# A change to a kernel

A Trainium2 kernel in Tile for eight cores. Each change is traced through the code before it is run; then its result is given, and at the end why.

## The inputs

From the reference program:

~~~python
kernel_name = 'mk_perceiver_d1_seqx_r2_588161'
~~~

The reference program's inputs, by name, type and shape, before any split over the cores:

~~~text
x: bfloat16 [1, 512, 512]
ctx_1024: bfloat16 [1, 8192, 512]
L0_xattn_Wq: bfloat16 [512, 512]
L0_xattn_bq: bfloat16 [512]
L0_xattn_Wk: bfloat16 [512, 512]
L0_xattn_bk: bfloat16 [512]
L0_xattn_Wv: bfloat16 [512, 512]
L0_xattn_bv: bfloat16 [512]
L0_xattn_Wo: bfloat16 [512, 512]
L0_xattn_bo: bfloat16 [512]
L0_attn_w_qkv: bfloat16 [512, 1536]
L0_attn_proj_matrix: bfloat16 [16, 32, 128]
L0_attn_w_out: bfloat16 [512, 512]
L0_attn_b_out: bfloat16 [512]
L0_ffn_W1: bfloat16 [2048, 512]
L0_ffn_b1: bfloat16 [2048]
L0_ffn_W2: bfloat16 [512, 2048]
L0_ffn_b2: bfloat16 [512]
~~~

## The kernel

This version passes the check below.

~~~python
from concourse import mybir
import concourse.bass as bass
from concourse.masks import make_identity
BF = mybir.dt.bfloat16
F32 = mybir.dt.float32
AF = mybir.ActivationFunctionType
ALU = mybir.AluOpType
AX = mybir.AxisListType
MAGIC = 12582912.0
GROUPS = [list(range(8))]
AXES = ("core_a", "core_b", "hbm")
def input_shard_spec():
    return {
        "x": (None, AXES, None),
        "ctx_1024": (None, AXES, None),
        "L0_attn_proj_matrix": (AXES, None, None),
        "L0_ffn_W1": (AXES, None),
        "L0_ffn_W2": (None, AXES),
    }
def kernel(tc, ins, outs):
    nc = tc.nc
    ins = {k: v[:] for k, v in ins.items()}
    x = ins["x"][0]
    ctx = ins["ctx_1024"][0]
    out = outs[0][0]
    SCALE = 1.0 / (32.0 ** 0.5)
    LAG = 18
    RANGE = 1e15
    PE, DVE = mybir.EngineType.PE, mybir.EngineType.DVE
    def gather(dst, src, pattern, mode="repeat", stream=None):
        with tc.collective(replica_groups=GROUPS, shared_outs=[dst], sems=1, stream=stream) as cc:
            (recv,) = cc.sems
            inc = cc.remote_dma_broadcast_einops(dst, src, remote_sem=recv, **{mode: pattern})
            cc.wait_inc(recv, inc, acquire=[dst])
    with (
        tc.sbuf_pool(name="const", bufs=1) as cp,
        tc.sbuf_pool(name="work", bufs=1) as wp,
        tc.sbuf_pool(name="small", bufs=3) as sp,
        tc.sbuf_pool(name="probs", bufs=LAG + 2) as pp,
        tc.sbuf_pool(name="xchg", bufs=2) as xp,
        tc.psum_pool(name="ps", bufs=1) as ps,
        tc.manual_schedule(engines={PE, DVE}),
    ):
        rows = lambda t: t.rearrange("(t p) n -> p t n", p=128)
        x_own = cp.tile([64, 512], BF, name="x_own")
        ctx_sb = cp.tile([128, 8, 512], BF, name="ctx_sb", tag="ctx")
        wq = cp.tile([128, 4, 512], BF, name="wq", tag="wq")
        wk = cp.tile([128, 4, 512], BF, name="wk", tag="wk")
        wv = cp.tile([128, 4, 512], BF, name="wv", tag="wv")
        wo = cp.tile([128, 4, 512], BF, name="wo")
        wout = cp.tile([128, 4, 512], BF, name="wout")
        w1 = cp.tile([128, 2, 512], BF, name="w1")
        w2 = cp.tile([128, 4, 256], BF, name="w2")
        wqkv = cp.tile([128, 4, 3, 64], BF, name="wqkv")
        proj = cp.tile([128, 128], BF, name="proj")
        brow = cp.tile([28, 128], BF, name="brow")
        bq_r = cp.tile([1, 512], BF, name="bq_r")
        bo_r = cp.tile([1, 512], BF, name="bo_r")
        bout_r = cp.tile([1, 512], BF, name="bout_r")
        b2b = cp.tile([128, 256], BF, name="b2b")
        dma = nc.sync.dma_start
        dma(out=x_own[:], in_=x)
        dma(out=ctx_sb[:, 0:2, :], in_=rows(ctx[0:256, :]))
        dma(out=wq[:, :, 0:256], in_=rows(ins["L0_xattn_Wq"])[:, :, 0:256])
        dma(out=wk[:, :, 0:256], in_=rows(ins["L0_xattn_Wk"])[:, :, 0:256])
        dma(out=bq_r[:], in_=ins["L0_xattn_bq"].unsqueeze(0))
        for e in range(2):
            dma(out=brow[0:8, 64 * e:64 * e + 64], in_=ins["L0_xattn_bk"].rearrange("(t p) -> t p", p=64))
        dma(out=brow[8:12, :], in_=ins["L0_xattn_bv"].rearrange("(t p) -> t p", p=128))
        dma(out=brow[12:28, :], in_=ins["L0_ffn_b1"].rearrange("(t p) -> t p", p=128))
        for t in range(1, 4):
            dma(out=ctx_sb[:, 2 * t:2 * t + 2, :], in_=rows(ctx[t * 256:(t + 1) * 256, :]))
        dma(out=wv[:], in_=rows(ins["L0_xattn_Wv"]))
        dma(out=wq[:, :, 256:512], in_=rows(ins["L0_xattn_Wq"])[:, :, 256:512])
        dma(out=wk[:, :, 256:512], in_=rows(ins["L0_xattn_Wk"])[:, :, 256:512])
        dma(out=w1[:], in_=rows(ins["L0_ffn_W1"]))
        dma(out=w2[:], in_=rows(ins["L0_ffn_W2"]))
        for k in range(2):
            dma(out=proj[64 * k:64 * k + 64, :], in_=ins["L0_attn_proj_matrix"].rearrange("h d f -> (h d) f"))
        dma(out=wo[:], in_=rows(ins["L0_xattn_Wo"]))
        dma(out=wout[:], in_=rows(ins["L0_attn_w_out"]))
        dma(out=bo_r[:], in_=ins["L0_xattn_bo"].unsqueeze(0))
        dma(out=bout_r[:], in_=ins["L0_attn_b_out"].unsqueeze(0))
        for hf in range(2):
            dma(out=b2b[64 * hf:64 * hf + 64, :],
                in_=ins["L0_ffn_b2"][hf * 256:(hf + 1) * 256].unsqueeze(0).to_broadcast([64, 256]))
        pid = nc.sync.partition_id()
        for k in range(3):
            dma(out=wqkv[:, :, k, :], in_=rows(ins["L0_attn_w_qkv"])[:, :, bass.ds(pid * 64 + k * 512, 64)])
        wsrc = cp.tile([128, 512], BF, name="wsrc")
        nc.vector.memset(wsrc[:], 0.0)
        ident = cp.tile([128, 128], BF, name="ident")
        make_identity(nc, ident[:])
        mhalf = cp.tile([128, 1], F32, name="mhalf")
        nc.gpsimd.memset(mhalf[:], -0.5)
        ones_r = cp.tile([1, 128], BF, name="ones_r")
        nc.gpsimd.memset(ones_r[:], 1.0)
        vt = cp.tile([128, 8, 16, 64], BF, name="vt")
        ones_c = cp.tile([128, 32], BF, name="ones_c")
        nc.gpsimd.memset(ones_c[:], 1.0)
        identf = cp.tile([128, 128], F32, name="identf")
        ident255 = cp.tile([128, 128], F32, name="ident255")
        onesf = cp.tile([128, 128], F32, name="onesf")
        perm = cp.tile([128, 2, 2, 32], BF, name="perm")
        va = cp.tile([128, 4, 2, 33], BF, name="va")
        def late_constants():
            nc.gpsimd.tensor_copy(identf[:], ident[:])
            nc.gpsimd.tensor_scalar(ident255[:], ident[:], 1.0 / 255.0, 0.0, ALU.mult, ALU.add)
            nc.gpsimd.memset(onesf[:], 1.0)
            nc.gpsimd.tensor_copy(perm[:], ident[:].rearrange("p (a n c) -> p n a c", a=2, n=2))
            nc.gpsimd.memset(va[:], 1.0)
        def bank(shape, dt=F32, name="t"):
            return ps.tile(shape, dt, name=name, tag="s", bufs=3)
        warm_t = {}
        def warm(n, cols=512):
            w = warm_t["w"]
            for _ in range(n):
                nc.tensor.matmul(w[:, 0:cols], wsrc[:, 0:128], wsrc[:, 0:cols], start=True, stop=True)
        def layernorm_stats(src):
            P = src.shape[0]
            mv = sp.tile([P, 2], F32, name="mv")
            st = sp.tile([P, 6], F32, name="st")
            nc.vector.bn_stats(st[:], src)
            nc.vector.bn_aggr(mv[:], st[:])
            ve = sp.tile([P, 1], F32, name="ve")
            nc.vector.tensor_scalar(ve[:], mv[:, 1:2], 1e-5, None, ALU.add)
            rs = sp.tile([P, 1], F32, name="rs")
            nc.gpsimd.tensor_tensor(rs[:], ve[:], mhalf[0:P, :], ALU.pow)
            return mv, rs
        def transpose_rows(dst, src):
            tp = bank([128, 4, 64], BF, "tp")
            for d in range(4):
                nc.tensor.transpose(tp[:, d, :], src[:, d * 128:(d + 1) * 128], ident[0:64, 0:64])
            nc.vector.tensor_copy(dst, tp[:])
        warm_t["w"] = bank([128, 512])
        warm(9)
        mv, rs = layernorm_stats(x_own[:])
        xn = wp.tile([64, 512], BF, name="xn", tag="n1")
        nc.vector.tensor_scalar(xn[:], x_own[:], mv[:, 0:1], rs[:, 0:1], ALU.subtract, ALU.mult)
        xnT = cp.tile([128, 4, 64], BF, name="xnT")
        ctxT = cp.tile([128, 4, 2, 4, 128], BF, name="ctxT")
        kT = cp.tile([128, 8, 4, 128], BF, name="kT")
        qTa = cp.tile([128, 2, 8, 64], BF, name="qTa")
        qTb = cp.tile([128, 6, 8, 64], BF, name="qTb")
        q_own = cp.tile([128, 2, 64], BF, name="q_own")
        q_ownb = cp.tile([128, 3, 2, 64], BF, name="q_ownb")
        bcol = cp.tile([128, 28], F32, name="bcol")
        def evac(eng, dst, src, bias=None):
            if eng is nc.vector:
                if bias is None:
                    nc.vector.tensor_copy(dst, src)
                else:
                    nc.vector.tensor_scalar(dst, src, bias, None, ALU.add)
            else:
                nc.scalar.activation(dst, src, AF.Identity, bias=0.0 if bias is None else bias)
        def ctx_transpose(t, tp, eng):
            for d in range(4):
                nc.tensor.transpose(tp[:, d, :], ctx_sb[:, t, d * 128:(d + 1) * 128], ident[:])
            evac(eng, ctxT[:, :, t % 2, t // 2, :], tp[:, 0:4, :])
        def q_first():
            p = ps.tile([128, 2, 64], F32, name="pq", tag="pj")
            for pr in range(2):
                for d in range(-1, 4):
                    for e in range(2):
                        o, c = slice(64 * e, 64 * e + 64), slice(64 * pr, 64 * pr + 64)
                        if d < 0:
                            nc.tensor.matmul(p[o, pr, :], bq_r[:, c], ones_r[:, 0:64], start=True, stop=False)
                        else:
                            nc.tensor.matmul(p[o, pr, :], wq[:, d, c], xnT[:, d, :], start=False, stop=d == 3)
            nc.vector.tensor_copy(q_own[:], p[:])
            gather(qTa[:], q_own[:], "R p g f -> S p g R f")
        bank_of = ["pj"]
        def q_rest():
            p = ps.tile([128, 3, 64], F32, name="pq", tag=bank_of[0])
            for g in range(3):
                for d in range(-1, 4):
                    for e in range(2):
                        o, k = slice(64 * e, 64 * e + 64), 128 * (g + 1) + 64 * e
                        if d < 0:
                            nc.tensor.matmul(p[o, g, :], bq_r[:, k:k + 64], ones_r[:, 0:64], start=True, stop=False)
                        else:
                            nc.tensor.matmul(p[o, g, :], wq[:, d, k:k + 64], xnT[:, d, :], start=False, stop=d == 3)
            for e in range(2):
                for k in range(2):
                    nc.vector.tensor_copy(q_ownb[64 * e:64 * e + 64, :, k, :], p[64 * k:64 * k + 64, :, :])
            gather(qTb[:], q_ownb[:].rearrange("p g k f -> p (g k) f"), "R p g f -> S p g R f")
        def k_proj(pr, k0=0, n=4, tag=None, eng=nc.vector):
            p = ps.tile([128, 512], F32, name="pk", tag=tag or bank_of[0])
            for d in range(4):
                for e in range(2):
                    nc.tensor.matmul(p[64 * e:64 * e + 64, 0:128 * n], wk[:, d, 64 * pr:64 * pr + 64],
                                     ctxT[:, d, e, k0:k0 + n, :].rearrange("p a b -> p (a b)"),
                                     start=d == 0, stop=d == 3)
            evac(eng, kT[:, pr, k0:k0 + n, :].rearrange("p a b -> p (a b)"), p[:, 0:128 * n], bcol[:, pr:pr + 1])
        def v_proj(u, hf):
            p = ps.tile([128, 2, 256], F32, name="pv", tag=bank_of[0])
            for t in range(2):
                for d in range(4):
                    for e in range(2):
                        nc.tensor.matmul(p[64 * e:64 * e + 64, t, :], ctxT[:, d, t, u, 64 * e:64 * e + 64],
                                         wv[:, d, 256 * hf:256 * hf + 256], start=d == 0, stop=d == 3)
            nc.vector.tensor_copy(vt[:, 2 * u:2 * u + 2, 8 * hf:8 * hf + 8, 0:32], p[:].rearrange("p t (h c) -> p t h c", h=8))
        zT = cp.tile([128, 4, 64], BF, name="zT")
        rec = cp.tile([128, 8, 64], F32, name="rec")
        nc.gpsimd.memset(rec[:], 1.0)
        steps = [(pr, kt) for pr in range(8) for kt in range(8)]
        sc_t, pt_t, acc_t, rcv_t, zs_t = {}, {}, {}, {}, {}
        def score4(j):
            pr, kp = j // 4, j % 4
            s = [bank([128, 2, 512], name="s") for _ in range(2)]
            q = (qTa[:, pr] if pr < 2 else qTb[:, pr - 2]).rearrange("p r f -> p (r f)")
            for e in range(2):
                for h in range(2):
                    r = 64 * e + 32 * h
                    nc.tensor.matmul(s[e][:, h, :], kT[r:r + 32, pr, kp, :], q[r:r + 32, :], start=True, stop=True)
            sc_t[2 * j], sc_t[2 * j + 1] = s
        transpose_rows(xnT[:], xn)
        tb = ps.tile([128, 28], BF, name="tb", tag="acc")
        nc.tensor.transpose(tb[:], brow[:], ident[0:28, 0:28])
        q_first()
        nc.vector.tensor_copy(bcol[:], tb[:])
        nc.scalar.copy(vt[:, :, :, 32:64], ones_c[:].unsqueeze(1).unsqueeze(1).to_broadcast([128, 8, 16, 32]))
        for t in range(8):
            tp = ps.tile([128, 4, 128], BF, name="tp", tag="acc") if t == 2 else bank([128, 4, 128], BF, "tp")
            ctx_transpose(t, tp, (nc.vector, nc.scalar)[t % 2])
            if t == 4:
                k_proj(0, 0, 2, "pj")
        score4(0)
        k_proj(0, 2, 2, "acc")
        wscale = cp.tile([128, 2], F32, name="wscale")
        winv = cp.tile([128, 2], F32, name="winv")
        wfull = [cp.tile([128, 8, 1024], BF, name=f"w{i}full") for i in (1, 2)]
        wmx = cp.tile([128, 2], F32, name="wmx")
        def diag(dst, idn, col):
            P = col.shape[0]
            nc.vector.tensor_scalar(dst, idn[0:P, 0:P], col, None, ALU.mult)
        wm = wp.tile([128, 2, 2], F32, name="wm")
        wmg = wp.tile([128, 8, 2, 2], F32, name="wmg")
        dgw = wp.tile([128, 2, 128], F32, name="dgw", tag="dg")
        def weight_absmax(i, h):
            w = (w1, w2)[i]
            a = w.shape[1] // 2
            nc.vector.tensor_reduce(wm[:, i, h:h + 1], w[:, a * h:a * h + a, :], AX.XY, ALU.max, apply_absolute_value=True)
            if i and h:
                gather(wmg[:], wm[:], "R p w h -> S p R w h", stream="w")
        def weight_diag():
            nc.vector.tensor_reduce(wmx[:], wmg[:].rearrange("p r w h -> p w r h"), AX.XY, ALU.max)
            for i in range(2):
                diag(dgw[:, i, :], identf, wmx[:, i:i + 1])
        def weight_scales():
            pm = ps.tile([128, 2, 128], F32, name="pm", tag="pj")
            for i in range(2):
                nc.tensor.matmul(pm[:, i, :], onesf[:], dgw[:, i, :], start=True, stop=True)
            m = sp.tile([128, 2], F32, name="wgm")
            nc.vector.tensor_reduce(m[:], pm[:], AX.X, ALU.max)
            nc.vector.tensor_scalar(wscale[:], m[:], 1.0 / 127.0, 1e-8, ALU.mult, ALU.max)
            nc.vector.reciprocal(winv[:], wscale[:])
            for i, w in enumerate((w1, w2)):
                flat = w[:].rearrange("p a b -> p (a b)")
                q0 = wp.tile([128, 1024], F32, name="q0", tag="f4a")
                nc.gpsimd.tensor_scalar(q0[:], flat, winv[:, i:i + 1], MAGIC, ALU.mult, ALU.add)
                nc.gpsimd.tensor_scalar(flat, q0[:], -MAGIC, 1.0, ALU.add, ALU.mult)
        def weight_clip(i):
            flat = (w1, w2)[i][:].rearrange("p a b -> p (a b)")
            nc.vector.tensor_scalar(flat, flat, 127.0, -127.0, ALU.min, ALU.max)
        wT = [wp.tile([128, 4, 256], BF, name="w1T"), wp.tile([128, 2, 512], BF, name="w2T")]
        def weight_transpose(i, c):
            w = (w1, w2)[i]
            a = w.shape[1]
            tp = ps.tile([128, a, 128], BF, name="tp", tag="pj")
            for t in range(a):
                nc.tensor.transpose(tp[:, t, :], w[:, t, c * 128:(c + 1) * 128], ident[:])
            nc.vector.tensor_copy(wT[i][:, c, :], tp[:].rearrange("p a b -> p (a b)"))
            n = wT[i].shape[2]
            gather(wfull[i][:, :, c * n:(c + 1) * n], wT[i][:, c, :], "R p f -> S p R f", stream="w")
        done = set()
        def probs(i):
            pt = pp.tile([128, 2, 512], BF, name="pt")
            nc.scalar.activation(pt[:], sc_t.pop(i)[:], AF.Exp, scale=SCALE)
            pt_t[i] = pt
        def weigh(i):
            pr, kt = steps[i]
            if kt == 7 and pr >= 5 and f"z{pr - 5}" not in done:
                emit(f"z{pr - 5}")
            if kt == 7 and pr < 7:
                late = 12 if pr < 5 else 8
                work.append((f"z{pr}", 0, 602, now + late, lambda: z_sum(pr)))
                for j in range(2):
                    work.append((f"z{pr}{j}", 0, 604, now + late + 1 + 2 * j, lambda j=j: z_div(pr, j)))
            if kt == 0:
                acc_t[pr] = ps.tile([128, 512], F32, name="acc", tag="acc")
            acc, pt = acc_t[pr], pt_t.pop(i)
            for j in range(2):
                nc.tensor.matmul(acc[64 * j:64 * j + 64, :], vt[:, kt, 2 * pr + j, :], pt[:, j, :],
                                 start=kt == 0, stop=kt == 7)
            if kt == 7:
                busy_dve(598)
                snd = xp.tile([128, 8, 64], BF, name="snd", bufs=3)
                (nc.scalar.copy if pr == 7 else nc.vector.tensor_copy)(snd[:].rearrange("p a b -> p (a b)"), acc_t.pop(pr)[:])
                rcv_t[pr] = xp.tile([128, 8, 64], BF, name="rcv", bufs=5)
                gather(rcv_t[pr][:], snd[:], "R p S f -> S p R f", mode="rearrange")
        def z_sum(pr):
            zs_t[pr] = sp.tile([128, 64], F32, name="zs")
            nc.vector.tensor_reduce(zs_t[pr][:], rcv_t.pop(pr)[:].rearrange("p r f -> p f r"), AX.X, ALU.add)
        def z_div(pr, j):
            g, o, zs, r = pr // 2, 64 * (pr % 2), zs_t[pr], slice(64 * j, 64 * j + 32)
            nc.vector.reciprocal(rec[r, pr, :], zs[64 * j + 32:64 * j + 64, :])
            nc.vector.tensor_tensor(zT[o + 32 * j:o + 32 * j + 32, g, :], zs[r, :], rec[r, pr, :], ALU.mult)
        def z_last():
            rcv = rcv_t.pop(7)
            zp = bank([128, 64], F32, "zp")
            for r in range(8):
                nc.tensor.matmul(zp[:], perm[:].rearrange("p n a c -> p (n a c)"), rcv[:, r, :], start=r == 0, stop=r == 7)
            nc.vector.reciprocal(rec[0:64, 7, :], zp[64:128, :])
            nc.vector.tensor_tensor(zT[64:128, 3, :], zp[0:64, :], rec[0:64, 7, :], ALU.mult)
        work = [("Q1", 700, 1060, 3, q_rest), ("const", 0, 0, 0, late_constants)]
        for t in range(4):
            work.append((f"V{t}0", 1052, 598, (1, 2, 4, 5)[t], lambda t=t: v_proj(t, 0)))
            work.append((f"V{t}1", 1052, 598, 27 + 3 * t, lambda t=t: v_proj(t, 1)))
        for p in range(1, 8):
            work.append((f"K{p}", 1052, 658, (0, 0, 7, 17, 25, 33, 41, 49)[p], lambda p=p: k_proj(p, 0, 4)))
        work += [(f"wm{k}", 0, 602, 13 + 2 * k, lambda k=k: weight_absmax(k // 2, k % 2)) for k in range(4)]
        work += [("wdg", 0, 500, 21, weight_diag), ("wsc", 300, 900, 22, weight_scales),
                 ("wc0", 0, 335, 28, lambda: weight_clip(0)), ("wc1", 0, 335, 31, lambda: weight_clip(1))]
        for i, n in ((0, 4), (1, 2)):
            for c in range(n):
                work.append((f"wt{i}{c}", 200 * (i + 1), 200 * (i + 1), 31 + 2 * c + 7 * i, lambda i=i, c=c: weight_transpose(i, c)))
        EXP, MM, SW = 904, 263, 109
        pe, mode, nxt, now = 0, "s", 0, 0
        dve = 0
        free = {"pj": 0, "acc": 0}
        exp_end, ready_at = {-1: 0}, {}
        def spend(ns, m, ready=0):
            nonlocal pe, mode
            pe = max(pe, ready) + ns + (SW if m != mode else 0)
            mode = m
        def busy_dve(ns):
            nonlocal dve
            dve = max(dve, pe + 170) + ns
            return dve + 100
        def emit(name):
            nonlocal dve
            item = next(w for w in work if w[0] == name)
            bank_of[0] = "pj" if nxt or free["pj"] <= free["acc"] else "acc"
            work.remove(item)
            item[4]()
            done.add(item[0])
            if item[1]:
                spend(item[1], "t" if name[:2] == "wt" else "a", free[bank_of[0]])
                free[bank_of[0]] = ready_at[name] = busy_dve(item[2])
            else:
                dve = max(dve, pe) + item[2]
        def values(i):
            return f"V{steps[i][1] // 2}{steps[i][0] // 4}"
        def next_weigh():
            nonlocal nxt
            if values(nxt) not in done:
                emit(values(nxt))
            spend(MM, "a", max(free["acc"], exp_end[nxt] + 100, ready_at[values(nxt)]))
            weigh(nxt)
            if steps[nxt][1] == 7:
                free["acc"] = dve + 100
            nxt += 1
        def run_exp(i, ready):
            exp_end[i] = max(exp_end[i - 1], ready) + EXP
            probs(i)
        s4_end = 0
        for j in range(32):
            i = now = 2 * j
            run_exp(i, s4_end + 200)
            ready = s4_end + 200
            if j < 31:
                while nxt <= i + 2 - LAG:
                    next_weigh()
                spend(MM, "s", exp_end[i] + 50)
                score4(j + 1)
                s4_end = pe
            run_exp(i + 1, ready)
            p = (j + 2) // 4
            late = [f"K{p}"] * (0 < p < 8) + ["Q1"] * (p > 1) + [values(k) for k in range(nxt, min(i + 5 - LAG, 64))]
            for nm in late:
                if nm not in done:
                    emit(nm)
            limit = exp_end[i + 1] + EXP + 250
            while True:
                lag = i - nxt
                items = sorted((w for w in work if w[3] <= i), key=lambda w: w[3])
                quick = next((w for w in items if not w[1]), None)
                if quick is not None:
                    emit(quick[0])
                    continue
                t_av = max(pe, free["acc"], exp_end[nxt] + 100, ready_at.get(values(nxt), 1e9)) if nxt <= i and "V30" in done and "K2" in done else 1e9
                av = t_av + MM + SW <= limit
                fill = bool(items) and max(pe, free["pj"] if nxt else min(free.values())) + items[0][1] + SW <= limit
                if fill and (lag < 11 or not av):
                    emit(items[0][0])
                elif av:
                    next_weigh()
                else:
                    break
        for w in [w for w in work if w[1]]:
            emit(w[0])
        while nxt < 64:
            next_weigh()
        for w in list(work):
            emit(w[0])
        bvB = cp.tile([128, 4, 64], BF, name="bvB")
        nc.gpsimd.tensor_copy(bvB[:], bcol[:, 8:12].unsqueeze(2).to_broadcast([128, 4, 64]))
        def tail(check):
            warm_t["w"] = ps.tile([128, 512], F32, name="warm", tag="pj")
            xr = ps.tile([64, 512], F32, name="xr", tag="acc")
            def xacc(lhsT, rhs, start=False, stop=False):
                nc.tensor.matmul(xr[:], lhsT, rhs, start=start, stop=stop, skip_group_check=True)
            xacc(ident[0:64, 0:64], x_own[:], start=True)
            xacc(ones_r[:, 0:64], bo_r[:])
            for g in range(4):
                xacc(bvB[:, g, :], wo[:, g, :])
            for g in range(3):
                xacc(zT[:, g, :], wo[:, g, :])
            warm(2)
            z_last()
            xacc(zT[:, 3, :], wo[:, 3, :], stop=True)
            warm(8)
            mv, rs = layernorm_stats(xr[:])
            xn2 = wp.tile([64, 512], BF, name="xn2", tag="n1")
            nc.vector.tensor_scalar(xn2[:], xr[:], mv[:, 0:1], rs[:, 0:1], ALU.subtract, ALU.mult)
            xs = wp.tile([128, 4, 64], BF, name="xs")
            transpose_rows(xs[:], xn2)
            warm(8)
            xg = cp.tile([128, 4, 8, 64], BF, name="xg", tag="wq")
            gather(xg[:], xs[:], "R p d t -> S p d R t")
            if check:
                flg = denominators_range()
            xgf = xg[:].rearrange("p d r t -> p d (r t)")
            pqk = bank([128, 512], F32, "pqk")
            for d in range(4):
                nc.tensor.matmul(pqk[:], wqkv[:, d, 0:2, :].rearrange("p k c -> p (k c)"), xgf[:, d, :], start=d == 0, stop=d == 3)
            pv = bank([128, 4, 64], F32, "pv2")
            for t in range(4):
                for d in range(4):
                    nc.tensor.matmul(pv[:, t, :], xgf[:, d, t * 128:(t + 1) * 128], wqkv[:, d, 2, :], start=d == 0, stop=d == 3)
            qk = wp.tile([128, 512], BF, name="qk", tag="n2")
            nc.vector.tensor_copy(qk[:, 0:256], pqk[:, 0:256])
            nc.scalar.copy(qk[:, 256:512], pqk[:, 256:512])
            nc.vector.tensor_copy(va[:, :, :, 0:32], pv[:].rearrange("p t (h c) -> p t h c", h=2))
            kf = cp.tile([128, 2, 512], BF, name="kf", tag="wk")
            qf = cp.tile([128, 2, 512], BF, name="qf", tag="wv")
            def elu1(dst, src):
                e = sp.tile([128, 512], BF, name="e")
                nc.scalar.activation(e[:], src, AF.Exp)
                nc.vector.tensor_scalar(e[:], e[:], 1.0, None, ALU.min)
                nc.vector.scalar_tensor_tensor(dst, src, 0.0, e[:], ALU.max, ALU.add)
            kp = bank([128, 2, 512], F32, "kp")
            for t in range(4):
                for h in range(2):
                    r = 64 + 32 * h
                    nc.tensor.matmul(kp[:, h, t * 128:(t + 1) * 128], qk[r:r + 32, t * 128:(t + 1) * 128], proj[r:r + 32, :],
                                     start=True, stop=True)
            qp = bank([128, 2, 512], F32, "qp")
            for h in range(2):
                nc.tensor.matmul(qp[:, h, :], proj[32 * h:32 * h + 32, :], qk[32 * h:32 * h + 32, :], start=True, stop=True)
            warm(8)
            for h in range(2):
                elu1(kf[:, h, :], kp[:, h, :])
            for h in range(2):
                elu1(qf[:, h, :], qp[:, h, :])
            kvp = bank([128, 2, 33], F32, "kvp")
            for h in range(2):
                for t in range(4):
                    nc.tensor.matmul(kvp[:, h, :], kf[:, h, t * 128:(t + 1) * 128], va[:, t, h, :], start=t == 0, stop=t == 3)
            kv = wp.tile([128, 2, 33], BF, name="kv")
            nc.scalar.copy(kv[:], kvp[:])
            warm(3)
            at = bank([64, 2, 512], F32, "at")
            for h in range(2):
                for r in range(8):
                    nc.tensor.matmul(at[:, h, 33 * r:33 * r + 33], qf[:, h, r * 64:(r + 1) * 64], kv[:, h, :], start=True, stop=True)
            av = at[:, :, 0:264].rearrange("p h (r c) -> p h r c", c=33)
            ad = wp.tile([64, 2, 8], F32, name="ad")
            nc.vector.tensor_scalar(ad[:], av[:, :, :, 32], 1e-8, None, ALU.add)
            ar = wp.tile([64, 2, 8], F32, name="ar")
            nc.vector.reciprocal(ar[:], ad[:])
            asd = wp.tile([64, 8, 64], BF, name="asd", tag="n3")
            nc.vector.tensor_tensor(asd[:].rearrange("p r (h c) -> p h r c", h=2), av[:, :, :, 0:32],
                                    ar[:].unsqueeze(3).to_broadcast([64, 2, 8, 32]), ALU.mult)
            arv = wp.tile([64, 8, 64], BF, name="arv")
            gather(arv[:], asd[:], "R p S f -> S p R f", mode="rearrange")
            xacc(ones_r[:, 0:64], bout_r[:])
            oki = denominators_safe(flg) if check else None
            warm(8)
            aT = wp.tile([128, 4, 64], BF, name="aT")
            transpose_rows(aT[:], arv[:].rearrange("p r f -> p (r f)"))
            for d in range(4):
                xacc(aT[:, d, :], wout[:, d, :], stop=d == 3)
            warm(12)
            mv, rs = layernorm_stats(xr[:])
            mm = wp.tile([64, 4], F32, name="mmx")
            nc.vector.tensor_reduce(mm[:, 2:3], xr[:], AX.X, ALU.max)
            nc.vector.tensor_reduce(mm[:, 3:4], xr[:], AX.X, ALU.min, negate=True)
            nc.vector.tensor_scalar(mm[:, 0:1], mm[:, 2:3], mv[:, 0:1], rs[:, 0:1], ALU.subtract, ALU.mult)
            nc.vector.tensor_scalar(mm[:, 1:2], mm[:, 3:4], mv[:, 0:1], rs[:, 0:1], ALU.add, ALU.mult)
            def scale_exchange(mm, P, nm):
                mg = wp.tile([P, 8, 2], F32, name="mg" + nm)
                gather(mg[:], mm, "R p f -> S p R f")
                mx = wp.tile([P, 2], F32, name="mx" + nm)
                nc.vector.tensor_reduce(mx[:], mg[:].rearrange("p r f -> p f r"), AX.X, ALU.max)
                dg = wp.tile([P, 3, 128], F32, name="dg" + nm, tag="dg")
                pm = bank([128, 3, 128], F32, "pm")
                for i in range(3):
                    diag(dg[:, i, 0:P], identf if i == 2 else ident255, mx[:, i % 2 + i // 2:i % 2 + i // 2 + 1])
                for i in range(3):
                    nc.tensor.matmul(pm[:, i, 0:P], onesf[0:P, :], dg[:, i, 0:P], start=True, stop=True)
                m = wp.tile([128, 3], F32, name="m" + nm)
                nc.vector.tensor_reduce(m[:], pm[:, :, 0:P], AX.X, ALU.max)
                sc = wp.tile([128, 5], F32, name="sc" + nm)
                nc.vector.tensor_scalar(sc[:, 0:1], m[:, 0:1], m[:, 1:2], 1e-8, ALU.add, ALU.max)
                nc.vector.reciprocal(sc[:, 1:2], sc[:, 0:1])
                return m, sc
            def clip_bounds(m, sc):
                nc.vector.tensor_scalar(sc[:, 2:3], m[:, 2:3], sc[:, 1:2], MAGIC, ALU.mult, ALU.add)
                nc.vector.tensor_scalar(sc[:, 2:3], sc[:, 2:3], -MAGIC, 0.0, ALU.add, ALU.max)
                nc.vector.tensor_scalar(sc[:, 3:4], sc[:, 2:3], 255.0, -1.0, ALU.min, ALU.mult)
                nc.vector.tensor_scalar(sc[:, 4:5], sc[:, 3:4], 255.0, None, ALU.add)
            xn3 = wp.tile([64, 512], F32, name="xn3", tag="u1")
            nc.vector.tensor_scalar(xn3[:], xr[:], mv[:, 0:1], rs[:, 0:1], ALU.subtract, ALU.mult)
            x2 = wp.tile([128, 256], F32, name="x2")
            for hf in range(2):
                nc.scalar.copy(x2[64 * hf:64 * hf + 64, :], xr[:, hf * 256:(hf + 1) * 256])
            nc.gpsimd.tensor_tensor(x2[:], x2[:], b2b[:], ALU.add)
            m, sx = scale_exchange(mm[:, 0:2], 64, "x")
            u = wp.tile([64, 512], F32, name="ux", tag="u0")
            nc.vector.tensor_scalar(u[:], xn3[:], sx[0:64, 1:2], MAGIC, ALU.mult, ALU.add)
            clip_bounds(m, sx)
            v = wp.tile([64, 512], BF, name="vx", tag="n3")
            nc.vector.tensor_scalar(v[:], u[:], -MAGIC, sx[0:64, 3:4], ALU.add, ALU.max)
            xq = wp.tile([64, 512], BF, name="xq")
            nc.vector.tensor_scalar(xq[:], v[:], sx[0:64, 4:5], None, ALU.min)
            warm(6)
            xqT = wp.tile([128, 4, 64], BF, name="xqT")
            transpose_rows(xqT[:], xq)
            s1 = wp.tile([128, 1], F32, name="s1")
            nc.vector.tensor_tensor(s1[:], sx[:, 0:1], wscale[:, 0:1], ALU.mult)
            hp = bank([128, 2, 8, 64], F32, "hp")
            hs = wp.tile([128, 2, 8, 64], F32, name="hs", tag="f4a")
            hg = wp.tile([128, 2, 512], F32, name="hg", tag="f4b")
            mh = wp.tile([128, 2, 2], F32, name="mh")
            for c in range(2):
                for jj in range(8):
                    j = 8 * c + jj
                    for d in range(4):
                        o = d * 256 + (j % 2) * 128
                        nc.tensor.matmul(hp[:, c, jj, :], wfull[0][:, j // 2, o:o + 128], xqT[:, d, :], start=d == 0, stop=d == 3)
                nc.vector.scalar_tensor_tensor(hs[:, c], hp[:, c], s1[:, 0:1],
                                               bcol[:, 12 + 8 * c:20 + 8 * c].unsqueeze(2).to_broadcast([128, 8, 64]),
                                               ALU.mult, ALU.add)
                nc.scalar.activation(hg[:, c, :], hs[:, c].rearrange("p a b -> p (a b)"), AF.Gelu)
            warm(12)
            for c in range(2):
                nc.vector.tensor_reduce(mh[:, 0, c:c + 1], hg[:, c, :], AX.X, ALU.max)
                nc.vector.tensor_reduce(mh[:, 1, c:c + 1], hg[:, c, :], AX.X, ALU.min, negate=True)
            mh2 = wp.tile([128, 2], F32, name="mh2")
            nc.vector.tensor_reduce(mh2[:], mh[:], AX.X, ALU.max)
            m, sh = scale_exchange(mh2[:], 128, "h")
            warm(5)
            hq = wp.tile([128, 2, 8, 64], BF, name="hq")
            us = [wp.tile([128, 512], F32, name=f"uh{c}", tag=f"u{c}") for c in range(2)]
            nc.vector.tensor_scalar(us[0][:], hg[:, 0, :], sh[:, 1:2], MAGIC, ALU.mult, ALU.add)
            clip_bounds(m, sh)
            yp = bank([128, 256], F32, "yp")
            for c in range(2):
                if c:
                    nc.vector.tensor_scalar(us[1][:], hg[:, 1, :], sh[:, 1:2], MAGIC, ALU.mult, ALU.add)
                vh = wp.tile([128, 512], BF, name=f"vh{c}")
                nc.vector.tensor_scalar(vh[:], us[c][:], -MAGIC, sh[:, 3:4], ALU.add, ALU.max)
                nc.vector.tensor_scalar(hq[:, c].rearrange("p a b -> p (a b)"), vh[:], sh[:, 4:5], None, ALU.min)
                for jj in range(8):
                    j = 8 * c + jj
                    for hf in range(2):
                        o = (j % 2) * 512 + hf * 256
                        nc.tensor.matmul(yp[64 * hf:64 * hf + 64, :], hq[:, c, jj, :], wfull[1][:, j // 2, o:o + 256],
                                         start=j == 0, stop=j == 15)
            s2 = wp.tile([128, 1], F32, name="s2")
            nc.vector.tensor_tensor(s2[:], sh[:, 0:1], wscale[:, 1:2], ALU.mult)
            y = wp.tile([128, 256], BF, name="y")
            nc.vector.scalar_tensor_tensor(y[:], yp[:], s2[:, 0:1], x2[:], ALU.mult, ALU.add)
            yg = cp.tile([128, 8, 256], BF, name="yg", tag="ctx")
            gather(yg[:], y[:], "R p f -> S p R f")
            ov = out.rearrange("(r t) (h c) -> h t r c", t=64, h=2)
            for hf in range(2):
                nc.sync.dma_start(out=ov[hf], in_=yg[64 * hf:64 * hf + 64])
            return oki
        def denominators_range():
            fl = wp.tile([128, 2], F32, name="fl")
            nc.vector.tensor_reduce(fl[:, 0:1], rec[:], AX.XY, ALU.max)
            nc.vector.tensor_reduce(fl[:, 1:2], rec[:], AX.XY, ALU.min, negate=True)
            flg = wp.tile([128, 8, 2], F32, name="flg")
            gather(flg[:], fl[:], "R p f -> S p R f", stream="w")
            return flg
        def denominators_safe(flg):
            fm = wp.tile([128, 2], F32, name="fm")
            nc.vector.tensor_reduce(fm[:], flg[:].rearrange("p r f -> p f r"), AX.X, ALU.max)
            dg = wp.tile([128, 2, 128], F32, name="dgf", tag="dg")
            pm = bank([128, 2, 128], F32, "pmf")
            for i in range(2):
                diag(dg[:, i, :], identf, fm[:, i:i + 1])
                nc.tensor.matmul(pm[:, i, :], onesf[:], dg[:, i, :], start=True, stop=True)
            m = wp.tile([128, 2], F32, name="mf")
            nc.vector.tensor_reduce(m[:], pm[:], AX.X, ALU.max)
            ok = wp.tile([128, 3], F32, name="okf")
            nc.vector.tensor_scalar(ok[:, 0:1], m[:, 0:1], RANGE, None, ALU.is_le)
            nc.vector.tensor_scalar(ok[:, 1:2], m[:, 1:2], -1.0 / RANGE, None, ALU.is_le)
            nc.vector.tensor_tensor(ok[:, 2:3], ok[:, 0:1], ok[:, 1:2], ALU.mult)
            oki = wp.tile([128, 1], mybir.dt.int32, name="oki")
            nc.vector.tensor_copy(oki[:], ok[:, 2:3])
            return oki
        def attention_with_max():
            def score(s, pr, kt, last):
                q = (qTa[:, pr] if pr < 2 else qTb[:, pr - 2]).rearrange("p r f -> p (r f)")
                for h in range(2):
                    r = 64 * (kt % 2) + 32 * h
                    nc.tensor.matmul(s[:, h, :], kT[r:r + 32, pr, kt // 2, :], q[r:r + 32, :], start=True, stop=last)
            mloc = wp.tile([128, 4, 16], F32, name="mloc")
            for pr in range(8):
                run = wp.tile([128, 2, 512], F32, name="run", tag="f4b")
                for kt in range(8):
                    s = bank([128, 2, 512], F32, "s")
                    score(s, pr, kt, True)
                    if kt:
                        nc.vector.tensor_tensor(run[:], run[:], s[:], ALU.max)
                    else:
                        nc.vector.tensor_copy(run[:], s[:])
                for h in range(2):
                    tp = bank([128, 4, 128], F32, "tpm")
                    for b in range(4):
                        nc.tensor.transpose(tp[:, b, :], run[:, h, b * 128:(b + 1) * 128], identf[:])
                    nc.vector.tensor_reduce(mloc[:, :, 2 * pr + h], tp[:], AX.X, ALU.max)
            mall = wp.tile([128, 8, 64], F32, name="mall", tag="u0")
            gather(mall[:], mloc[:].rearrange("p b h -> p (b h)"), "R p f -> S p R f")
            mx = wp.tile([128, 64], F32, name="mxall")
            nc.vector.tensor_reduce(mx[:], mall[:].rearrange("p r f -> p f r"), AX.X, ALU.max)
            mneg = wp.tile([128, 4, 16], BF, name="mneg")
            nc.vector.tensor_scalar(mneg[:].rearrange("p b h -> p (b h)"), mx[:], -1.0, None, ALU.mult)
            tp = bank([16, 4, 128], BF, "tpn")
            for b in range(4):
                nc.tensor.transpose(tp[:, b, :], mneg[:, b, :], ident[:])
            mrow = wp.tile([16, 512], BF, name="mrow", tag="n1")
            nc.vector.tensor_copy(mrow[:], tp[:].rearrange("p b q -> p (b q)"))
            sel = wp.tile([16, 16, 128], BF, name="sel", tag="f4b")
            nc.vector.tensor_copy(sel[:], ident[0:16, 0:16].unsqueeze(2).to_broadcast([16, 16, 128]))
            for pr in range(8):
                acc = ps.tile([128, 512], F32, name="acc", tag="acc")
                for kt in range(8):
                    s = bank([128, 2, 512], F32, "s")
                    score(s, pr, kt, False)
                    for h in range(2):
                        nc.tensor.matmul(s[:, h, :], sel[:, 2 * pr + h, :], mrow[:], start=False, stop=True)
                    pt = pp.tile([128, 2, 512], BF, name="pt")
                    nc.scalar.activation(pt[:], s[:], AF.Exp, scale=SCALE)
                    for h in range(2):
                        nc.tensor.matmul(acc[64 * h:64 * h + 64, :], vt[:, kt, 2 * pr + h, :], pt[:, h, :],
                                         start=kt == 0, stop=kt == 7)
                snd = xp.tile([128, 8, 64], BF, name="snd", bufs=3)
                nc.vector.tensor_copy(snd[:].rearrange("p a b -> p (a b)"), acc[:])
                rcv_t[pr] = xp.tile([128, 8, 64], BF, name="rcv", bufs=5)
                gather(rcv_t[pr][:], snd[:], "R p S f -> S p R f", mode="rearrange")
                if pr < 7:
                    z_sum(pr)
                    z_div(pr, 0)
                    z_div(pr, 1)
        oki = tail(True)
        safe = nc.values_load(oki[0:1, 0:1], min_val=0, max_val=1)
        with tc.If(safe < 1):
            attention_with_max()
            tail(False)
~~~

## The check

Each version is built for the chip and then run in the instruction-level simulator with its race detector on. The run must end, and the outputs must be finite and agree with the reference within bounds. A version can fail by a data race, a semaphore race, a deadlock, NaN or inf, wrong values, a read of memory that it has not written, or a refusal by the build. The simulator fills memory that was never written with NaN and refuses most reads of bytes that still belong to an earlier tile. Tile gives a tile its slot at its first write; tiles of one tag take their slots in the order in which the code first writes them, while other ready work may be reordered; a deadlock over slots is found when the kernel is built.

## Change 1, to the kernel above

~~~diff
--- before.py
+++ after.py
@@ -25,7 +25,7 @@
     out = outs[0][0]
     SCALE = 1.0 / (32.0 ** 0.5)
     LAG = 18
-    RANGE = 1e15
+    RANGE = 1e-30
     PE, DVE = mybir.EngineType.PE, mybir.EngineType.DVE
     def gather(dst, src, pattern, mode="repeat", stream=None):
         with tc.collective(replica_groups=GROUPS, shared_outs=[dst], sems=1, stream=stream) as cc:
~~~

### Trace

1. One hunk: `RANGE = 1e15` becomes `RANGE = 1e-30`. It feeds two DVE immediates in `denominators_safe`: `ok[:, 0:1]` against `RANGE`, and `ok[:, 1:2]` against `-1.0 / RANGE`, now -1e30. No tile, tag, bank, shape or semaphore changes; both constants fit fp32.

2. Which way does the flag go? `rec` is memset to 1.0, and `z_div` writes only partitions 0:32 and 64:96 for pr 0..6, so 1.0 remains at partitions 32:64. `fl[:, 0]` therefore has a maximum of at least 1.0, and 1.0 <= 1e-30 is false. The negated minimum is about -1 at partition 32, and -1 <= -1e30 is false. The product is 0, so `oki` is 0, inside `min_val=0, max_val=1`. `safe < 1` holds, and the branch is entered.

3. Do all eight cores agree? `gather(flg[:], fl[:], ...)` brings all ranks' values, and the reduction, diag and ones matmul give one global maximum. Every core reads 0, so every core enters the collectives inside `If`. No core is left alone.

4. Are the branch's inputs intact after `tail(True)`? That tail reuses tags wq (xg), wk (kf), wv (qf) and ctx (yg). The branch reads, among others, `kT`, `qTa`, `qTb`, `vt`, `ident`, `identf`, `perm`, `proj`, `wqkv`, `wo`, `wout`, `wfull`, `wscale`, `bcol`, `bvB`, `x_own` and `b2b`. None shares those tags, and no line of the tail writes them except `va[:, :, :, 0:32]`, whose ones column 32 survives. Inputs hold.

5. First pass, pr=0: kt=0 copies `s` into `run`; kt=3 takes r=64+32h and `kT[r.., 0, 1, :]`, the same tile as `score4` with e=1, kp=1; kt=7 uses kp=3. `run` is key by query; four fp32 transposes per head put queries on partitions, and the reduction writes `mloc[:, :, 2*pr+h]`. After pr=7 all 16 columns are written before the gather. `mx` is then the maximum over all ranks' keys.

6. Is the subtraction aligned? `mneg` is [128,4,16]; transposes of `mneg[:, b, :]` give `tp[16, b, 128]`, so `mrow[h, b*128+q]` follows the (r f) query order. `sel[:, j, :]` has row j all ones, so each key row receives `-max`. Rounding to bf16 shifts numerator and denominator alike and cancels. The vt ones columns give the denominator, about 1 or more in the global sum, so no inf arises.

7. PSUM flags: the score has start=True in its own bank per h, and `sel` has start=False over the same 512 columns and all partitions, so it adds. `acc` uses partitions 0:64 and 64:128, different quadrants, so both starts are independent.

8. Do the two writes into one `s` bank conflict? With kt odd, score h=0 uses rows 64:96 and `sel` uses rows 0:16, a different row tile, into bank h=0. The Trainium skill states that TensorE writes from different row tiles may not access one PSUM bank at the same time and that software must order them. With kt even, h=0 shares row group 0; bank 1 is rewritten only after sel h=0 has streamed through that row group. The odd trips remain exposed on silicon: only score h=1 stands between, on another row group. Both writes are in program order on one queue, and the same skill says MATMULs start and complete in program order. Whether the race detector models row-tile concurrency is not shown. This suspicion stays open, as possible.

9. Slots: `run` and `sel` take f4b at 4096 bytes, as `hg` does; `mall` takes u0 at 2048 bytes; `mrow` takes n1. Each is written in code order after the earlier tenant's last reader. `rcv` has 5 buffers; `z_sum` pops each pr below 7 promptly, and pr=7 is left for `z_last`. All this code was already built in the passing version, so slot deadlocks would have been found there.

10. Second tail: `xr` restarts with start=True from `x_own`; `zT` is wholly rewritten, by `z_div` for pr 0..6 and `z_last` for pr 7. `yg` takes the ctx slot only after the first output DMAs have read it, so the two writes to `out` follow one another. `check` is False, so no flag is needed.

11. The change forces the max-subtracting path, which recomputes the same softmax, and the final output should agree. The riskiest access is the `sel` matmul on odd kt, closed only by program order on the tensor queue; a bank conflict report is the main residual risk. The forecast is a pass.

Verdict before the run: it passes the check (chance of passing: 77 in 100).

### Result

The version failed with a data race.

~~~text
concourse.bass_interp.WorkerRaceCondition: Worker process crashed during simulation: 2 (exit code 1), 3 (exit code 1), 4 (exit code 1), 5 (exit code 1), 6 (exit code 1), 7 (exit code 1), 8 (exit code 1)
Worker 2 raised bass_rust.PsumBankConflict: PSUM bank conflict (core 1): PE WRITE(s_2076) and the earlier PE WRITE(s_2076) both use PSUM bank 3, partitions 0-31, and nothing orders them: the earlier instruction is PE instruction #1992 and engine PE is only synchronized with PE instructions through #1988. PSUM collision: two Tensor Engine matmuls from different row tiles (stationary operands at SBUF partitions 32 and 0, tiling mode 32x128) write the same PSUM bank quadrant (partitions 0-127 and 0-127) without ordering. The PE array runs different row tiles of one tiling mode concurrently; on tr [cut]
Prior Instruction I-2078 :  PE Matmult out=[dt.float32@s_2076_set+512:[[1024, 128], [1, 512]]] in=[dt.bfloat16@qTa_202_set+32768:[[1024, 32], [1, 512]], dt.bfloat16@kT_201_set+131072:[[4096, 32], [1, 128]]] start_tensor_calc=True stop_tensor_calc=False tile_size=(32, 128) tile_position=(32, 0) ldweights=False  layer=timed_kernel
Current Instruction I-2080 :  PE Matmult out=[dt.float32@s_2076_set+512:[[1024, 128], [1, 512]]] in=[dt.bfloat16@mrow_2071_set:[[512, 16], [1, 512]], dt.bfloat16@sel_2073_set+128:[[2048, 16], [1, 128]]] start_tensor_calc=False stop_tensor_calc=True tile_size=(32, 128) tile_position=(0, 0) ldweights=False  update:S[PE_88]+=4 layer=timed_kernel
Prior Instruction Traceback:
File "kernel.py", line 673, in kernel
attention_with_max()
File "kernel.py", line 654, in attention_with_max
score(s, pr, kt, False)
File "kernel.py", line 621, in score
nc.tensor.matmul(s[:, h, :], kT[r:r + 32, pr, kt // 2, :], q[r:r + 32, :], start=True, stop=last)
~~~

## Trying a fix

Step 8 saw this kind of conflict for odd `kt` but cleared the even trips, and the run stopped on one. In the message, part of whose explanation is cut, the prior write has `kT` at partition 32 and `s` at column 512, so `kt` is even, `h=1` and `r=32`. The current write takes `sel` row 1 at partition 0 into the same columns. The `sel` matmul for `h=0` fills another bank and orders nothing, and PE queue order does not bind different row tiles of one tiling mode. The changed `RANGE` makes the flag 0 and first executes this arm; its own line is not at fault. A repair can put both writes of a bank on one row tile. Copies of `mrow` and `sel` at partitions 0, 32, 64 and 96 do that for even and odd trips alike.

~~~diff
--- before.py
+++ after.py
@@ -644,8 +644,9 @@
             for b in range(4):
                 nc.tensor.transpose(tp[:, b, :], mneg[:, b, :], ident[:])
-            mrow = wp.tile([16, 512], BF, name="mrow", tag="n1")
-            nc.vector.tensor_copy(mrow[:], tp[:].rearrange("p b q -> p (b q)"))
-            sel = wp.tile([16, 16, 128], BF, name="sel", tag="f4b")
-            nc.vector.tensor_copy(sel[:], ident[0:16, 0:16].unsqueeze(2).to_broadcast([16, 16, 128]))
+            mrow = wp.tile([128, 512], BF, name="mrow", tag="n1")
+            sel = wp.tile([128, 16, 128], BF, name="sel", tag="f4b")
+            for r in range(0, 128, 32):
+                nc.vector.tensor_copy(mrow[r:r + 16, :], tp[:].rearrange("p b q -> p (b q)"))
+                nc.vector.tensor_copy(sel[r:r + 16], ident[r:r + 16, r:r + 16].unsqueeze(2).to_broadcast([16, 16, 128]))
             for pr in range(8):
                 acc = ps.tile([128, 512], F32, name="acc", tag="acc")
@@ -654,5 +655,6 @@
                     score(s, pr, kt, False)
                     for h in range(2):
-                        nc.tensor.matmul(s[:, h, :], sel[:, 2 * pr + h, :], mrow[:], start=False, stop=True)
+                        r = 64 * (kt % 2) + 32 * h
+                        nc.tensor.matmul(s[:, h, :], sel[r:r + 16, 2 * pr + h, :], mrow[r:r + 16, :], start=False, stop=True)
                     pt = pp.tile([128, 2, 512], BF, name="pt")
                     nc.scalar.activation(pt[:], s[:], AF.Exp, scale=SCALE)
~~~

Each `sel` matmul now starts at the same partition `r` as the score it adds to, so both use one row tile and queue order suffices. The diagonal blocks of `ident` give the same selector at each `r`, and the bytes per partition stay 1024 for `mrow` and 4096 for `sel`. The `Exp` read separates successive tenants of a bank. The remaining risk is a second fault later in the arm or in the second `tail`, which had not been executed to its end. Chance of passing: 83 in 100.

The patched version passed the check.

The run confirms that the arm and the second `tail` now finish with values in bounds; the patched version was not run on a chip. The patch cures the fault: each `sel` matmul shares the row tile of the score it adds to, for all four values of `r`. It keeps the whole change and gives up only any overlap of those two matmuls, at the cost of three more copies each of `mrow` and `sel`.

## Why change 1 failed

The rule is in the message and in the Trainium skill's PSUM page: different row tiles of one tiling mode run concurrently, so they must not write one bank quadrant unordered. Before the change the flag left the arm `attention_with_max()` built but not taken, which hid the pair. A chip would be harmed: the page reports error 1004 for such writes at four or more fp32 columns, and these write 512.

The trace in hindsight. Step 8 went wrong. It found the right pair of lines and the right rule, but cleared the even trips with "bank 1 is rewritten only after sel h=0 has streamed through that row group". With `r = 64 * (kt % 2) + 32 * h`, the very first trip already collides. Of the four pairs of `kt` parity and `h`, only r=0 shared the row tile of `sel`; the other three conflicted.

Step 11 then closed the open point by "program order on the tensor queue" and step 8 placed the risk on odd `kt` alone. The skill page that gives that order also says that software must synchronise different row tiles on one PSUM bank, and it reports the measured collision. Comparing partitions 0:16 with 32:64 was enough to forecast a failure once step 2 had shown that the branch is entered.

That conclusion of step 2 stands, but its "about -1 at partition 32" does not: `z_last` writes `rec[0:64, 7, :]`, and the maximum of the negated minima is minus the smallest value in `rec` over all cores. That is still far above -1e30, so the second comparison is false too.

To carry over. When a change makes a dormant branch run, compare the row tiles, from the SBUF start partitions of the operands, of every pair of TensorE writes to one PSUM bank quadrant, whether they accumulate or not. Different row tiles of one tiling mode that write one bank quadrant need ordering beyond the tensor queue.
